# A change to a kernel

A Trainium2 kernel in raw Bass. Each change is traced through the code before it is run; then its result is given, and at the end why.

## The inputs

From the reference program:

~~~python
kernel_name = 'mk_perceiver_d4_seqx_r8_11f6d2'
~~~

The reference program's inputs, by name, type and shape:

~~~text
x: float32 [64, 32, 128]
ctx_1024: float32 [64, 257, 128]
mask_1xSxS2_ff0: float32 [1, 32, 257]
mask_BxS2_ik0: int32 [64, 257]
L0_xattn_kernel_q: float32 [1, 1, 128, 128]
L0_xattn_kernel_k: float32 [1, 1, 128, 128]
L0_xattn_kernel_v: float32 [1, 1, 128, 128]
L0_xattn_bias_q: float32 [128]
L0_xattn_bias_k: float32 [128]
L0_xattn_bias_v: float32 [128]
L0_attn_Wqkv: float32 [128, 384]
L0_attn_Wproj: float32 [128, 128]
L0_attn_cascade_w: float32 [15]
L0_ffn_centroids: float32 [8, 128]
L0_ffn_ln_g: float32 [8, 128]
L0_ffn_ln_b: float32 [8, 128]
L0_ffn_w1: float32 [8, 512, 128]
L0_ffn_b1: float32 [8, 512]
L0_ffn_w2: float32 [8, 128, 512]
L0_ffn_b2: float32 [8, 128]
L1_xattn_Wq: float32 [128, 1024]
L1_xattn_bq: float32 [1024]
L1_xattn_Wk: float32 [128, 1024]
L1_xattn_bk: float32 [1024]
L1_xattn_Wv: float32 [128, 1024]
L1_xattn_bv: float32 [1024]
L1_xattn_Wo: float32 [1024, 128]
L1_xattn_bo: float32 [128]
L1_attn_Wq: float32 [1024, 128]
L1_attn_Wk: float32 [1024, 128]
L1_attn_Wv: float32 [1024, 128]
L1_attn_Wa: float32 [1024, 128]
L1_attn_ba: float32 [1024]
L1_attn_Wb: float32 [16, 128]
L1_attn_bb: float32 [16]
L1_attn_Wg: float32 [16, 128]
L1_attn_bg: float32 [16]
L1_attn_WaR: float32 [1024, 128]
L1_attn_baR: float32 [1024]
L1_attn_Wo: float32 [128, 1024]
L1_attn_ln_w: float32 [128]
L1_attn_ln_b: float32 [128]
L1_ffn_weight: float32 [128, 128]
L1_ffn_bias: float32 [128]
L2_xattn_q_w: float32 [128, 128]
L2_xattn_q_b: float32 [128]
L2_xattn_k_w: float32 [128, 128]
L2_xattn_k_b: float32 [128]
L2_xattn_v_w: float32 [128, 128]
L2_xattn_v_b: float32 [128]
L2_attn_wq: float32 [128, 16, 64]
L2_attn_bq: float32 [16, 64]
L2_attn_wk: float32 [128, 16, 64]
L2_attn_bk: float32 [16, 64]
L2_attn_wv: float32 [128, 16, 64]
L2_attn_bv: float32 [16, 64]
L2_attn_wo: float32 [16, 64, 128]
L2_attn_bo: float32 [128]
L2_ffn_gate_w: float32 [16, 128]
L2_ffn_Wg: float32 [16, 512, 128]
L2_ffn_Wu: float32 [16, 512, 128]
L2_ffn_Wd: float32 [16, 128, 512]
L2_ffn_Sg: float32 [256, 128]
L2_ffn_Su: float32 [256, 128]
L2_ffn_Sd: float32 [128, 256]
L3_xattn_Wq: float32 [128, 128]
L3_xattn_bq: float32 [128]
L3_xattn_Aq: float32 [16, 128]
L3_xattn_Bq: float32 [128, 16]
L3_xattn_Wf: float32 [256, 128]
L3_xattn_bf: float32 [256]
L3_xattn_Af: float32 [16, 128]
L3_xattn_Bf: float32 [256, 16]
L3_xattn_Wp: float32 [128, 128]
L3_xattn_bp: float32 [128]
L3_xattn_Ap: float32 [16, 128]
L3_xattn_Bp: float32 [128, 16]
L3_attn_Wq: float32 [128, 128]
L3_attn_Wk: float32 [128, 128]
L3_attn_Wv: float32 [128, 128]
L3_attn_Wo: float32 [128, 128]
L3_ffn_Ws: float32 [8, 128]
L3_ffn_bs: float32 [8]
L3_ffn_W1: float32 [8, 128, 128]
L3_ffn_b1: float32 [8, 128]
L3_ffn_W2: float32 [8, 128, 128]
L3_ffn_b2: float32 [8, 128]
~~~

## The kernel

This version passes the check below. Parts that the changes do not touch are left out, as marked.

~~~python
from contextlib import ExitStack
import concourse.bass as bass
import numpy as np
from concourse import mybir
PHASES = (0, 1, 2, 3, 4, 5, 6, 7, 8, 9, 10, 11)
F32 = mybir.dt.float32
BF16 = mybir.dt.bfloat16
I32 = mybir.dt.int32
ALU = mybir.AluOpType
ACT = mybir.ActivationFunctionType
AX = mybir.AxisListType
ds = bass.ds
# ... lines 13 to 19 left out
NCH = N // CH
# ... lines 21 to 26 left out
for _name, _w in (("ident", 128), ("mean", 128), ("blk8", 128), ("blk64", 128), ("meanT", 128),
                  ("blk32", 128), ("hmask", H), ("hmask4", 4), ("causal", T), ("cos", T), ("sin", T), ("iota", H),
                  ("eps", 1), ("ones", 128), ("bits", 32)):
    CONST[_name] = (_at, _w)
    _at += _w
CW = _at
def constants():
    c = np.zeros((128, CW), np.float32)
    def put(name, a):
        o, w = CONST[name]
        c[:a.shape[0], o:o + w] = a
    p = np.arange(128)
    put("ident", np.eye(128, dtype=np.float32))
    put("mean", np.full((128, 128), 1.0 / D, np.float32))
    put("blk8", (p[:, None] // 8 == p[None] // 8).astype(np.float32))
    put("blk64", (p[:, None] // 64 == p[None] // 64).astype(np.float32))
    put("blk32", (p[:, None] // T == p[None] // T).astype(np.float32))
    put("meanT", (p[:, None] // T == p[None] // T).astype(np.float32) / T)
    put("hmask", (p[:, None] // 8 == np.arange(H)[None]).astype(np.float32))
    put("hmask4", (p[:, None] % 32 // 8 == np.arange(4)[None]).astype(np.float32))
    put("causal", np.where(np.arange(T)[None] > (p % T)[:, None], NEG, 0.0).astype(np.float32))
    hd = D // H
    inv = (np.float32(1.0) / np.float32(10000.0) ** (np.arange(0, hd, 2, dtype=np.float32) / np.float32(hd)))
    t = np.arange(T, dtype=np.float32)
    cos, sin = np.zeros((128, T), np.float32), np.zeros((128, T), np.float32)
    for h in range(H):
        f = t[:, None] * (inv * np.float32(10000.0 ** (h / H)))[None]
        cos[h * hd:(h + 1) * hd] = np.repeat(np.cos(f).T, 2, 0)
        s = np.repeat(np.sin(f).T, 2, 0)
        s[0::2] *= -1
        sin[h * hd:(h + 1) * hd] = s
    put("cos", cos)
    put("sin", sin)
    put("iota", np.tile(np.arange(H, dtype=np.float32), (128, 1)))
    put("eps", np.full((128, 1), LN_EPS, np.float32))
    put("ones", np.ones((128, 128), np.float32))
    put("bits", np.tile((2.0 ** np.arange(32)).astype(np.float32), (128, 1)))
    return c
class Steps:
    def __init__(self, eng, sem, i=0, per=0, base=0):
        self.eng, self.sem, self.i, self.per, self.base, self.n = eng, sem, i, per, base, 0
    def __call__(self, ins):
        ins.then_inc(self.sem, 1)
        self.n += 1
        self.eng.wait_ge(self.sem, self.i * self.per + self.base + self.n)
    def end(self):
        assert self.per == 0 or self.n == self.per, (self.n, self.per)
class Core:
    def __init__(self, nc, ctx, arr, out):
        self.nc, self.ctx, self.arr, self.out = nc, ctx, arr, out
        self.X = self.sb("X", [128, N])
        self.XN = self.sb("XN", [128, N])
        self.c = self.sb("consts", [128, CW])
        self.psum = ctx.enter_context(nc.psum_tensor("psum", [128, 8, 512], F32))
        self.ps = [self.psum[:, k, :] for k in range(8)]
        self.ln_calls = 0
    def sb(self, name, shape, dt=F32, ctx=None):
        return (ctx or self.ctx).enter_context(self.nc.sbuf_tensor(name, shape, dt))
    def sem(self, name):
        return self.nc.alloc_semaphore(name=name)
    def const(self, name, rows=128):
        o, w = CONST[name]
        return self.c[:rows, o:o + w]
def load_state(k):
    nc = k.nc
    state_in = k.sem("state_in")
    with nc.Block() as block:
        @block.sync
        def _(sp):
            sp.dma_start(k.X[:], k.arr["xT"]).then_inc(state_in, 16)
            sp.dma_start(k.c[:], k.arr["consts"]).then_inc(state_in, 16)
            sp.wait_ge(state_in, 32)
def store_state(k):
    nc = k.nc
    state_out = k.sem("state_out")
    with nc.Block() as block:
        @block.sync
        def _(sp):
            sp.dma_start(k.out, k.X[:]).then_inc(state_out, 16)
            sp.wait_ge(state_out, 16)
# ... lines 107 to 118 stand in the diff
            @block.sync
            def _(sp):
                loaded, pairs = weights
                for tile, name in pairs:
                    sp.dma_start(tile, k.arr[name]).then_inc(loaded, 16)
        @block.tensor
        def _(pe):
            for c in range(NCH):
                for j in range(per):
                    t = c * per + j
                    mm = nc.tensor.transpose(k.ps[c][:, j * 128:(j + 1) * 128], src[:, t * 128:(t + 1) * 128],
# ... lines 130 to 137 stand in the diff
        def _(act):
# ... lines 139 to 147 stand in the diff
                    nc.scalar.copy(d, k.ps[NCH + c][:]).then_inc(s["done"], 1)
# ... lines 149 to 156 stand in the diff
                dve.wait_ge(s["rows"], c + 1)
                for j in range(per):
                    ins = nc.vector.bn_stats(stats[:, c, j, :], k.ps[c][:, j * 128:(j + 1) * 128])
                ins.then_inc(s["stats"], 1)
                dve.wait_ge(s["stats"], c + 1)
                for j in range(per):
                    ins = nc.vector.bn_aggr(mv[:, c, j, :], stats[:, c, j, :])
                ins.then_inc(s["var"], 1)
            moments(0)
            moments(1)
            for c in range(NCH):
# ... lines 168 to 179 stand in the diff
    nc, ph, nm = k.nc, ExitStack(), "l0x_"
    s = {n: k.sem(nm + n) for n in ("pad", "bias", "q_mm", "q", "kp_mm", "kp", "v_mm", "v0", "v", "sc_mm", "sc",
                                    "turned", "o_mm", "x")}
    ctx_in = [k.sem(nm + f"ctx{j}") for j in range(2)]
    groups, width, third = B // 4, STRIP * 32, STRIP // 3
    with ph:
        wq, wk, wv = (k.sb(nm + n, [128, D], ctx=ph) for n in ("wq", "wk", "wv"))
        bcol = k.sb(nm + "bcol", [128, 2], ctx=ph)
        bqs = k.sb(nm + "bqs", [128, 1], ctx=ph)
        bv = k.sb(nm + "bv", [128, third, D], ctx=ph)
        mask = k.sb(nm + "mask", [128, S2], ctx=ph)
        q = k.sb(nm + "q", [128, N], ctx=ph)
        ctxT = k.sb(nm + "ctxT", [128, 2, 4, width], ctx=ph)
        kp = k.sb(nm + "kp", [128, 4, SP2], ctx=ph)
        v = k.sb(nm + "v", [128, 2, STRIP, D], ctx=ph)
        sc = k.sb(nm + "sc", [128, 2, width], ctx=ph)
        scT = k.sb(nm + "scT", [128, 2, STRIP, 32], ctx=ph)
        kp_ps, sc_ps, v_ps, o_ps = k.ps[0], k.ps[1], k.ps[2:4], k.ps[4:8]
        scale = float(1.0 / np.sqrt(np.float32(D)))
        weights = loads(k, "l0x_", ((wq[:], "L0_xattn_kernel_q"), (wk[:], "L0_xattn_kernel_k"),
                                         (wv[:], "L0_xattn_kernel_v"), (bcol[:], "l0x_bcol"), (bv[:], "l0x_bv"),
                                         (mask[:], "l0x_mask")))
        yield weights
        end_load(k, weights)
        block = ph.enter_context(nc.Block())
        @block.sync
        def _(sp):
            for g in range(groups):
                if g >= 2:
                    sp.wait_ge(s["v_mm"], 3 * (g - 1))
                sp.dma_start(ctxT[:, g % 2, :, :SP2],
                             k.arr["ctxT"][:, g * 4 * SP2:(g + 1) * 4 * SP2].rearrange("p (c m) -> p c m", c=4)
                             ).then_inc(ctx_in[g % 2], 16)
        @block.tensor
        def _(pe):
            def keys(g, c):
                t = 4 * g + c
                if c == 0:
                    pe.wait_ge(ctx_in[g % 2], (g // 2 + 1) * 16)
                if t > 0:
                    pe.wait_ge(s["kp"], t)
                nc.tensor.matmul(kp_ps[:, :SP2], wk[:], ctxT[:, g % 2, c, :SP2], start=True, stop=True
                                 ).then_inc(s["kp_mm"], 1)
            def values(g, m):
                t = 3 * g + m
                if t == 0:
                    pe.wait_ge(s["pad"], 1)
                if t >= 2:
                    pe.wait_ge(s["v0"], t - 1)
                for j in range(third):
                    at = (m * third + j) * 32
                    for c in range(4):
                        mm = nc.tensor.matmul(v_ps[t % 2][32 * c:32 * c + 32, j * D:(j + 1) * D],
                                              ctxT[:, g % 2, c, at:at + 32], wv[:], start=True, stop=True)
                mm.then_inc(s["v_mm"], 1)
            def score(g):
                pe.wait_ge(s["kp"], 4 * g + 4)
                if g > 0:
                    pe.wait_ge(s["sc"], g)
                for c in range(4):
                    at = (4 * g + c) * T
                    mm = nc.tensor.matmul(sc_ps[32 * c:32 * c + 32, :S2], q[:, at:at + T], kp[:, c, :S2], start=True,
                                          stop=True)
                mm.then_inc(s["sc_mm"], 1)
            def merge(g):
                pe.wait_ge(s["turned"], g + 1)
                pe.wait_ge(s["v"], 3 * g + 3)
                if g > 0:
                    pe.wait_ge(s["x"], g)
                for j in range(STRIP):
                    for c in range(4):
                        r = slice(32 * c, 32 * c + 32)
                        mm = nc.tensor.matmul(o_ps[c][:, :T], v[r, g % 2, j, :], scT[r, g % 2, j, :], start=(j == 0),
                                              stop=(j == STRIP - 1))
                mm.then_inc(s["o_mm"], 1)
            for c in range(NCH):
                nc.tensor.matmul(o_ps[c][:], wq[:], k.XN[:, c * CH:(c + 1) * CH], start=True, stop=True
                                 ).then_inc(s["q_mm"], 1)
            for g in range(groups):
                keys(g, 0)
                values(g, 0)
                keys(g, 1)
# ... lines 262 to 272 left out
        def _(act):
            def take_keys(g, c):
# ... lines 275 to 277 left out
                nc.scalar.activation(kp[:, c, :], kp_ps[:, :SP2], ACT.Relu, bias=bcol[:, 1:2]).then_inc(s["kp"], 1)
# ... lines 279 to 282 left out
            act.wait_ge(s["bias"], 1)
            for c in range(NCH):
                act.wait_ge(s["q_mm"], c + 1)
                nc.scalar.activation(q[:, c * CH:(c + 1) * CH], o_ps[c][:], ACT.Relu, bias=bqs[:], scale=scale
# ... lines 287 to 296 left out
        def _(dve):
# ... lines 298 to 324 left out
            nc.vector.tensor_scalar(bqs[:], bcol[:, 0:1], scale, None, ALU.mult).then_inc(s["bias"], 1)
# ... lines 326 to 333 left out
def small_scores(k, nm, w, scores, rotary, keys_from):
    nc, ph = k.nc, ExitStack()
    s = {n: k.sem(nm + n) for n in ("proj_mm", "low_mm", "low", "qk", "spread", "spread2", "sc_mm", "sc", "kept", "steps")}
    with ph:
# ... lines 338 to 343 left out
        def spread_batch(eng, t, b):
            at = (t * TB + b) * T
            return eng.tensor_tensor(spread[:, t % 2, b], q[:, at:at + T].unsqueeze(1).to_broadcast([128, H, T]),
                                     k.const("hmask").unsqueeze(2).to_broadcast([128, H, T]), ALU.mult)
# ... lines 348 to 399 left out
        def _(dve):
            dve.sem_inc(s["qk"], 1)
            dve.sem_inc(s["sc"], 2)
            cos, sin = (k.const(n).unsqueeze(1).to_broadcast([128, CH // T, T]) for n in ("cos", "sin"))
# ... lines 404 to 433 left out
def small_values(k, nm, w, attT, values_from, lora):
    nc, ph = k.nc, ExitStack()
    s = {n: k.sem(nm + n) for n in ("stage", "v_mm", "v", "low_mm", "low", "tile", "u_mm", "own", "o", "low2_mm", "low2",
                                    "out_mm", "x")}
    with ph:
# ... lines 439 to 463 left out
        def _(pe):
            with pe.Fori(0, NCH) as c:
# ... lines 466 to 469 left out
                for t in range(4):
# ... lines 471 to 473 left out
                    if lora:
                        nc.tensor.matmul(o_ap, low[:, 0, t * 128:(t + 1) * 128], w["Bv"], start=False, stop=False)
                        mm = nc.tensor.matmul(o_ap, k.const("ones", 1), w["bv"], start=False, stop=True)
# ... lines 477 to 496 left out
        def _(dve):
            dve.sem_inc(s["own"], 4)
            dve.sem_inc(s["x"], 1)
            with dve.Fori(0, NCH) as c:
                for t in range(4):
                    dve.wait_ge(s["u_mm"], c * 4 + (t + 1))
                    for b in range(TB):
                        nc.vector.tensor_tensor(own[:, t % 2, b], u_ps[b][:, :128].rearrange("p (h q) -> p h q", h=4),
                                                k.const("hmask4").unsqueeze(2).to_broadcast([128, 4, T]),
# ... lines 506 to 517 left out
def loads(k, nm, pairs):
    return k.sem(nm + "loaded"), pairs
# ... lines 520 to 525 left out
def l0_attn(k):
    nc, ph = k.nc, ExitStack()
    s = {n: k.sem("l0a_" + n) for n in ("bias_mm", "shifted", "exp", "att", "turned", "kept", "steps")}
    with ph:
# ... lines 530 to 540 left out
        with ExitStack() as st:
            NT = N // 128
# ... lines 543 to 549 left out
            def _(pe):
                with pe.Fori(0, H) as h:
                    pe.wait_ge(s["att"], h + 1)
                    nc.tensor.matmul(k.ps[0][:], k.const("meanT"), att[:].rearrange("p n s -> p (n s)"), start=True,
# ... lines 554 to 567 left out
            def _(dve):
                nc.vector.memset(att[:], 0.0).then_inc(s["att"], 1)
                with dve.Fori(0, H) as h:
                    step = Steps(dve, s["steps"], h, 5)
                    dve.wait_ge(s["bias_mm"], h + 1)
                    step(nc.vector.scalar_tensor_tensor(
                        out=a[:], in0=bias_ps, scalar=cw[:, ds(h, 1)],
                        in1=k.const("causal").unsqueeze(1).to_broadcast([128, NT, T]), op0=ALU.mult, op1=ALU.add))
# ... lines 576 to 579 left out
                    nc.vector.tensor_tensor(a[:], a[:], bc(mx), ALU.subtract).then_inc(s["shifted"], 1)
# ... lines 581 to 589 left out
def l3_xattn(k):
    nc, ph = k.nc, ExitStack()
    s = {n: k.sem("l3x_" + n) for n in ("shifted", "exp", "att", "turned", "kept", "steps")}
    with ph:
# ... lines 594 to 608 left out
        w.update(bq=bcol[:, 0:1], bk=bcol[:, 1:2], bp=bcol[:, 2:3], bv=bv[:])
        small_scores(k, "l3xs_", w, scores, False, head)
        with ExitStack() as st:
# ... lines 612 to 631 left out
            def _(dve):
                with dve.Fori(0, N // 256) as i:
                    step = Steps(dve, s["steps"], i, 8)
                    for j in range(2):
                        step(nc.vector.scalar_tensor_tensor(
                            out=a[:, j], in0=scores[:, ds(i * 2 + j, 1)].rearrange("p o h s -> p (o h) s"),
                            scalar=float((D // H) ** -0.5),
                            in1=k.const("causal").unsqueeze(1).to_broadcast([128, H, T]), op0=ALU.mult, op1=ALU.add))
                        step(nc.vector.tensor_reduce(mx[:, j], a[:, j], AX.X, ALU.max))
                        nc.vector.tensor_tensor(a[:, j], a[:, j], bc(mx[:, j]), ALU.subtract).then_inc(s["shifted"], 1)
# ... lines 642 to 651 left out
NT = N // 128
def add_normed(k, nm):
    nc, done = k.nc, k.sem(nm + "residual")
    with nc.Block() as block:
        @block.vector
        def _(dve):
            nc.vector.tensor_tensor(k.X[:], k.X[:], k.XN[:], ALU.add).then_inc(done, 1)
            dve.wait_ge(done, 1)
def routed_experts(k, nm, e, f4, gated):
    nc, ph, cap = k.nc, ExitStack(), 256
# ... lines 662 to 666 left out
    names = ("in", "fill", "gate_mm", "row_mm", "ssum", "pick", "pick0", "hot", "rank_mm", "steps", "stats", "var", "std",
             "row", "place", "which", "w_idx", "xt_mm", "xe", "up_mm", "h", "y_mm", "y0", "y", "own", "own_i", "turn_mm", "x",
             "resid")
    s = {n: k.sem(nm + n) for n in names}
    sent, put = k.sem(nm + "sent"), [k.sem(nm + f"put{j}") for j in range(2)]
    w_in = [k.sem(nm + f"w_in{j}") for j in range(nw)]
    x_in = [k.sem(nm + f"x_in{j}") for j in range(2)]
    back = [k.sem(nm + f"back{j}") for j in range(NCH)]
    xtab = nc.dram_tensor(nm + "xtab", (tiles * cap, row), F32, kind="Internal").ap()
    ytab = nc.dram_tensor(nm + "ytab", (N + tiles * cap, D), F32, kind="Internal").ap()
    with ph:
        sb = lambda n, shape, dt=F32: k.sb(nm + n, shape, dt, ctx=ph)
# ... lines 679 to 685 left out
        before, each, base = sb("before", [128, e, NT + 1]), sb("each", [128, e, NT]), sb("base", [128, e, NT])
        num, need, ends = sb("num", [128, e, 1]), sb("need", [128, e, e]), sb("ends", [128, e + 1])
        nt, shift, one = sb("nt", [128, e]), sb("shift", [128, e]), sb("one", [128, e * NT])
        which, wide = sb("which", [128, tiles]), sb("wide", [128, tiles, e])
        pos_i, w_i, own_i = sb("pos_i", [128, NT], I32), sb("w_i", [128, tiles], I32), sb("own_i", [128, 2 * halves], I32)
        stats, mv, std = sb("stats", [128, NT, 6]), sb("mv", [128, NT, 2]), sb("std", [128, NT])
# ... lines 692 to 722 left out
        def _(pe):
            def turn(j):
# ... lines 725 to 727 left out
                for i in range(halves):
                    mm = nc.tensor.transpose(k.ps[j % 2][:, i * 128:(i + 1) * 128], xin[:, j % 2, i, :D], k.const("ident"))
# ... lines 730 to 754 left out
            for t in range(NT):
                mm = nc.tensor.transpose(k.ps[1 + t // 4][:, (t % 4) * 128:(t % 4 + 1) * 128],
                                         k.XN[:, t * 128:(t + 1) * 128], k.const("ident"))
# ... lines 758 to 762 left out
            nc.tensor.matmul(k.ps[5][:, NT * e:2 * NT * e], k.const("ones"), flat, start=True, stop=True
# ... lines 764 to 774 left out
            for c in range(NCH):
# ... lines 776 to 780 left out
                for t in range(4 * c, 4 * c + 4):
                    mm = nc.tensor.transpose(k.ps[c][:, (t % 4) * 128:(t % 4 + 1) * 128], res[:, t, :], k.const("ident"))
                mm.then_inc(s["turn_mm"], 1)
        @block.scalar
        def _(act):
            if gated:
                act.wait_ge(s["pick0"], 1)
                nc.scalar.activation(sig[:], p[:], ACT.Sigmoid).then_inc(s["ssum"], 1)
                for t in range(NT):
                    if t % 4 == 0:
                        act.wait_ge(s["var"], t // 4 + 1)
                        nc.scalar.activation(std[:, t:t + 4], mv[:, t:t + 4, 1], ACT.Sqrt, bias=k.const("eps")
                                             ).then_inc(s["std"], 1)
# ... lines 794 to 796 left out
            for j in range(tiles):
                act.wait_ge(w_in[j % nw], fetched(j))
                for f in range(f4):
# ... lines 800 to 803 left out
                    nc.scalar.activation(h[:, j % 2, f, :], k.ps[2 + u % 4][:, (f % 2) * cap:(f % 2 + 1) * cap], ACT.Relu,
                                         bias=w[:, j % nw, ob1 + f:ob1 + f + 1]).then_inc(s["h"], 1)
        @block.vector
        def _(dve):
            step = Steps(dve, s["steps"])
            vc, tt = nc.vector, nc.vector.tensor_tensor
            iota = k.const("iota")[:, :e].unsqueeze(1).to_broadcast([128, NT, e])
# ... lines 811 to 822 left out
            else:
                step(tt(p[:], logits, bs[:].unsqueeze(1).to_broadcast([128, NT, e]), ALU.add))
                step(vc.tensor_reduce(mx[:], p[:], AX.X, ALU.max))
                tt(p[:], p[:], bc(mx[:]), ALU.subtract).then_inc(s["pick0"], 1)
# ... lines 827 to 849 left out
            step(tt(base[:], base[:], each[:], ALU.subtract))
# ... lines 851 to 854 left out
            step(tt(shift[:], ends[:, :e], base[:, :, 0], ALU.subtract))
# ... lines 856 to 865 left out
            step(tt(rank[:], rank[:], shift[:].unsqueeze(1).to_broadcast([128, NT, e]), ALU.add))
# ... lines 867 to 870 left out
            def moments(c):
                dve.wait_ge(s["row_mm"], c + 1)
                for t in range(4 * c, 4 * c + 4):
                    ins = vc.bn_stats(stats[:, t, :], rows_ps(t))
                ins.then_inc(s["stats"], 1)
                dve.wait_ge(s["stats"], c + 1)
                for t in range(4 * c, 4 * c + 4):
                    ins = vc.bn_aggr(mv[:, t, :], stats[:, t, :])
                ins.then_inc(s["var"], 1)
            if gated:
                moments(0)
                for c in range(NCH):
                    if c + 1 < NCH:
                        moments(c + 1)
                    dve.wait_ge(s["std"], c + 1)
                    step(vc.reciprocal(std[:, 4 * c:4 * c + 4], std[:, 4 * c:4 * c + 4]))
                    for t in range(4 * c, 4 * c + 4):
                        vc.tensor_scalar(xrow[:, t, :D], rows_ps(t), mv[:, t, 0:1], std[:, t:t + 1], ALU.subtract,
# ... lines 889 to 960 left out
def l2_ffn(k):
    yield None
    nc, ph, e, cap = k.nc, ExitStack(), 16, N * 2 // 16
    per, halves, nw, row, fc = 128 // e, cap // 128, 5, D + e, 4
    span = N // per
# ... lines 966 to 970 left out
    s = {n: k.sem("l2f_" + n) for n in names}
    w_in = [k.sem(f"l2f_w_in{j}") for j in range(nw)]
    got = [k.sem(f"l2f_got{j}") for j in range(3)]
    put = [k.sem(f"l2f_put{j}") for j in range(2)]
    back = [k.sem(f"l2f_back{j}") for j in range(NCH)]
    tab = nc.dram_tensor("l2f_tab", (N, row), F32, kind="Internal").ap()
    acc = [nc.dram_tensor(f"l2f_acc{j}", (N, D), F32, kind="Internal").ap() for j in range(2)]
    with ph:
        sb = lambda n, shape, dt=F32: k.sb("l2f_" + n, shape, dt, ctx=ph)
# ... lines 980 to 1010 left out
        def _(sp):
# ... lines 1012 to 1023 left out
            for j in range(per):
                sp.dma_start(spread[j:128:per, :], rep[j:128:per, j * span:(j + 1) * span]).then_inc(s["spread"], 16)
# ... lines 1026 to 1037 left out
        def _(pe):
# ... lines 1039 to 1056 left out
            def places(ex):
                if ex >= 1:
                    pe.wait_ge(s["cbs"], ex)
                for j in range(per):
                    r = ex * per + j
# ... lines 1062 to 1074 left out
            def turn(ex):
# ... lines 1076 to 1078 left out
                for j in range(halves):
                    mm = nc.tensor.transpose(unit_ps[ex * 5 % 3][:, j * 128:(j + 1) * 128], xg[:, ex % 3, j, :D],
                                             k.const("ident"))
# ... lines 1082 to 1106 left out
            for t in range(NT):
                mm = nc.tensor.transpose(k.ps[1 + t // 4][:, (t % 4) * 128:(t % 4 + 1) * 128],
                                         k.XN[:, t * 128:(t + 1) * 128], k.const("ident"))
                if t % 4 == 3:
                    mm.then_inc(s["row_mm"], 1)
            for t in range(NT):
                if t % 4 == 0:
                    pe.wait_ge(s["prep"], t // 4 + 1)
                mm = nc.tensor.transpose(k.ps[(5 + t // 4) % 8][:, (t % 4) * 128:(t % 4 + 1) * 128], prep[:, t, :],
                                         k.const("ident"))
# ... lines 1117 to 1121 left out
            for r in range(rounds):
                shared(r)
                pe.wait_ge(s["flag"], r + 1)
                nc.tensor.matmul(k.ps[1][:, r:r + 1], k.const("blk8"), flag[:], start=True, stop=True
# ... lines 1126 to 1128 left out
            nc.tensor.matmul(k.ps[1][:, 16:17], k.const("blk8"), gcnt[:], start=True, stop=False)
# ... lines 1130 to 1154 left out
            for c in range(NCH):
                pe.wait_ge(s["sums"], c + 1)
                for t in range(4 * c, 4 * c + 4):
                    mm = nc.tensor.transpose(k.ps[c][:, (t % 4) * 128:(t % 4 + 1) * 128], sums[:, 0, t, :],
                                             k.const("ident"))
                mm.then_inc(s["turn_mm"], 1)
        @block.scalar
        def _(act):
# ... lines 1163 to 1170 left out
            def high(ex):
# ... lines 1172 to 1178 left out
                nc.scalar.activation(junk2[:], cbs[:, ex % 2, :], ACT.Relu, bias=slot1, scale=-1.0, accum_out=count[:, 1, ex:ex + 1]
# ... lines 1180 to 1187 left out
            for c in range(NCH):
                nc.scalar.copy(prep[:, c * 4:(c + 1) * 4, :].rearrange("p t (e j) -> p t e j", j=per),
                               p[:, c * 4:(c + 1) * 4, :].unsqueeze(3).to_broadcast([128, 4, e, per])
# ... lines 1191 to 1208 left out
        def _(dve):
# ... lines 1210 to 1246 left out
            nc.vector.tensor_copy(hot[:], k.const("ident"))
# ... lines 1248 to 1252 left out
            nc.vector.tensor_tensor(p, logits, bc(mx), ALU.subtract).then_inc(s["sm_in"], 1)
# ... lines 1254 to 1259 left out
            for r in range(rounds):
# ... lines 1261 to 1267 left out
                step(nc.vector.tensor_scalar(bit[:], k.ps[1][:, r:r + 1], 1.0, float(1 << (3 * (rounds - 1 - r))),
                                             ALU.subtract, ALU.mult))
                step(nc.vector.tensor_tensor(thr[:], thr[:], bit[:], ALU.bitwise_or))
            t = thr[:].bitcast(F32)
            dve.wait_ge(s["spread"], per * 16)
# ... lines 1273 to 1345 left out
def l1_ffn(k):
    nc, ph = k.nc, ExitStack()
    magic = 1.5 * 2.0 ** 23
    s = {n: k.sem("l1f_" + n) for n in ("wq", "w_mm", "wT", "src", "tok_mm", "steps", "xq", "xqT_mm", "xqT", "out_mm",
                                        "out", "turn_mm", "x")}
    with ph:
        wt = k.sb("l1f_wt", [128, D], ctx=ph)
        bias = k.sb("l1f_bias", [128, 1], ctx=ph)
# ... lines 1354 to 1358 left out
        weights = loads(k, "l1f_", ((wt[:], "L1_ffn_weight"), (bias[:], "l1f_bias")))
# ... lines 1360 to 1365 left out
        def rounded(step, out, v):
            step(nc.vector.tensor_scalar(v, v, magic, None, ALU.add))
            step(nc.vector.tensor_scalar(v, v, magic, None, ALU.subtract))
            return nc.vector.tensor_scalar(out, v, 127.0, -128.0, ALU.min, ALU.max)
        @block.vector
        def _(dve):
            step = Steps(dve, s["wq"])
            step(nc.vector.tensor_copy(identb[:], k.const("ident")))
# ... lines 1374 to 1378 left out
            with dve.Fori(0, NCH) as c:
# ... lines 1380 to 1389 left out
                step(nc.vector.tensor_scalar(tmp[:], k.ps[3][:], wsc[:, 0:1], bias[:], ALU.mult, ALU.add))
# ... lines 1391 to 1394 left out
        def _(pe):
            pe.wait_ge(s["wq"], 8)
            nc.tensor.transpose(xqT_ps[:, :D], wqb[:], identb[:]).then_inc(s["w_mm"], 1)
            with pe.Fori(0, NCH) as c:
                pe.wait_ge(s["src"], c + 1)
                for t in range(4):
                    ins = nc.tensor.transpose(k.ps[0][:, t * 128:(t + 1) * 128], src[:, t * 128:(t + 1) * 128],
                                              k.const("ident"))
# ... lines 1403 to 1414 left out
                for t in range(4):
                    ins = nc.tensor.transpose(k.ps[3][:, t * 128:(t + 1) * 128], y[:, t * 128:(t + 1) * 128],
                                              k.const("ident"))
# ... lines 1418 to 1428 left out
def l2_attn(k):
    nc, ph, hp, w2 = k.nc, ExitStack(), H // 2, 1024
    s = {n: k.sem("l2a_" + n) for n in ("src", "v_mm", "v", "p_mm", "neg", "exp", "relu", "phi", "a_mm", "a", "y_mm", "rec",
                                        "quot", "turn_mm", "ones", "y", "o_mm", "x", "steps")}
    with ph:
# ... lines 1434 to 1451 left out
        def _(pe):
            with pe.Fori(0, NCH) as c:
# ... lines 1454 to 1461 left out
                for n in range(hp + 4):
# ... lines 1463 to 1470 left out
                    if 0 <= m < hp:
# ... lines 1472 to 1475 left out
                        for h in range(2):
                            r = slice(h * 64, h * 64 + 64)
                            for t in range(4):
                                cols = slice(t * 128, t * 128 + 128)
                                mm = nc.tensor.matmul(a_ps[h][:, cols], phi[r, m % 2, 1, cols], phi[r, m % 2, 0, cols],
# ... lines 1481 to 1493 left out
                    if 0 <= m < hp:
                        pe.wait_ge(s["quot"], c * 16 + (m * 2 + 4))
                        pe.wait_ge(s["y"], c * 8 + (m + 1))
                        for t in range(4):
                            mm = nc.tensor.transpose(turn_ps[:, t * 128:(t + 1) * 128],
                                                     quot[:, m % 2, t].rearrange("p h d -> p (h d)"), k.const("ident"))
# ... lines 1500 to 1508 left out
        def _(act):
            act.sem_inc(s["relu"], 2)
            with act.Fori(0, NCH) as c:
                act.wait_ge(s["x"], c + 1)
                nc.scalar.copy(src[:], k.XN[:, ds(c * CH, CH)]).then_inc(s["src"], 1)
                for n in range(hp + 3):
                    for j in range(2 if n < hp else 0):
# ... lines 1516 to 1518 left out
                        nc.scalar.activation(pos[:, n % 2, j, :], p_ps[j][:], ACT.Relu,
                                             bias=(bq, bk)[j][:, n:n + 1]).then_inc(s["relu"], 1)
# ... lines 1521 to 1536 left out
        def _(dve):
# ... lines 1538 to 1541 left out
            blk = k.const("blk32").unsqueeze(1).to_broadcast([128, 4, 128])
# ... lines 1543 to 1583 left out
def l3_attn(k):
    nc, ph = k.nc, ExitStack()
    s = {n: k.sem("l3a_" + n) for n in ("src", "p_mm", "neg", "exp", "relu", "phi", "v", "kv_mm", "kv", "y_mm", "rec", "y",
                                        "o_mm", "x", "steps")}
    with ph:
# ... lines 1589 to 1612 left out
                def out(n):
                    pe.wait_ge(s["kv"], c * 16 + (n + 5))
                    for j, bank in enumerate((num_ps, den_ps)):
                        ins = nc.tensor.matmul(bank[:, n * T:(n + 1) * T], kv[:, n % 4, j * D:(j + 1) * D],
                                               phi[:, 0, n * T:(n + 1) * T], start=True, stop=True)
                    ins.then_inc(s["y_mm"], 1)
# ... lines 1619 to 1646 left out
        def _(dve):
# ... lines 1648 to 1651 left out
            blk = k.const("blk8").unsqueeze(1).to_broadcast([128, 2, D])
# ... lines 1653 to 1675 left out
def l1_xattn(k):
    nc, ph, hp = k.nc, ExitStack(), H // 2
    with ph:
        wqk, wvo = (k.sb("l1x_" + n, [128, H, D], ctx=ph) for n in ("wqk", "wvo"))
        bqk, bo = k.sb("l1x_bqk", [128, H], ctx=ph), k.sb("l1x_bo", [128, 2], ctx=ph)
        with ExitStack() as st:
            s = {n: k.sem("l1x_" + n) for n in ("w_mm", "w", "b_mm", "b")}
# ... lines 1683 to 1722 left out
def strip_attention(k, nm, wqk, bqk, wvo, bo, ph):
    nc = k.nc
    s = {n: k.sem(nm + n) for n in ("q_mm", "qx", "s_mm", "mx", "exp", "rec", "norm", "pt", "u_mm", "u", "o_mm", "x",
                                    "pad")}
    keys_in, vals_in = ([k.sem(nm + f"{n}{j}") for j in range(2)] for n in ("keys_in", "vals_in"))
# ... lines 1728 to 1735 left out
    cols = lambda g: slice(g * 128, g * 128 + 128)
    with nc.Block() as block:
# ... lines 1738 to 1749 left out
        def _(pe):
            def project(g, r):
# ... lines 1752 to 1757 left out
                for h in range(4):
                    mm = nc.tensor.matmul(m_ps[:, h * 128:(h + 1) * 128], wqk[:, 4 * r + h, :], k.XN[:, cols(g)],
# ... lines 1760 to 1808 left out
        def _(act):
            def exp(g, n):
# ... lines 1811 to 1814 left out
                nc.scalar.activation(p[:, t % 4, :S2], s_ps[t % 3][:, :S2], ACT.Exp, bias=col[:, 0, t % 4:t % 4 + 1],
# ... lines 1816 to 1830 left out
        def _(dve):
# ... lines 1832 to 1842 left out
            def inverse(t):
                dve.wait_ge(s["exp"], t + 1)
                nc.vector.reciprocal(col[:, 2, t % 4:t % 4 + 1], col[:, 1, t % 4:t % 4 + 1]).then_inc(s["rec"], 1)
# ... lines 1846 to 1851 left out
            def result(g):
                dve.wait_ge(s["o_mm"], g + 1)
                x = k.X[:, cols(g)]
# ... lines 1855 to 1860 left out
            for t in range(last + 2):
                if t < last:
                    maximum(t)
                if 1 <= t <= last:
                    inverse(t - 1)
# ... lines 1866 to 1879 left out
def l2_xattn(k):
    yield None
    nc, ph, nm = k.nc, ExitStack(), "l2x_"
    names = ("w", "q_mm", "q", "qx", "k_mm", "v_mm", "keys", "vals", "mask", "table", "s_mm", "mx", "exp", "rec", "lane",
             "t_mm", "pt0", "pt1", "u_mm", "own", "sum", "o", "x", "pad")
    s = {n: k.sem(nm + n) for n in names}
    ctx_in, mask_in = ([k.sem(nm + f"{n}{j}") for j in range(2)] for n in ("ctx_in", "mask_in"))
    table = nc.dram_tensor("l2x_table", (1, B * SP2), BF16, kind="Internal").ap()
    turns = B // 2
    with ph:
# ... lines 1890 to 1933 left out
        def _(pool):
            pool.wait_ge(s["q"], NCH)
            with pool.Fori(0, turns) as i:
                for l in range(2):
                    pool.wait_ge(s["s_mm"], i * 8 + (l * 4 + 4))
                    nc.gpsimd.tensor_tensor(qx[:, l], q[:, ds((i * 2 + l) * T, T)].unsqueeze(1).to_broadcast([128, 4, T]),
                                            k.const("hmask4").unsqueeze(2).to_broadcast([128, 4, T]), ALU.mult
                                            ).then_inc(s["qx"], 1)
        @block.tensor
        def _(pe):
# ... lines 1944 to 1974 left out
            def turn(i, l, j):
# ... lines 1976 to 1980 left out
                for c in range(NKC):
                    mm = nc.tensor.transpose(t_ps[j % 2][:KC, c * 128:(c + 1) * 128], p[:, j, c * KC:(c + 1) * KC],
                                             k.const("ident"))
# ... lines 1984 to 2030 left out
        def _(act):
# ... lines 2032 to 2035 left out
            def take_keys(i, l):
# ... lines 2037 to 2039 left out
                nc.scalar.activation(keys[:, sl, :], k_ps[:, :SP2], ACT.Identity, bias=b[:, 1:2]).then_inc(s["keys"], 1)
# ... lines 2041 to 2045 left out
            def exp(i, l, j):
# ... lines 2047 to 2051 left out
                nc.scalar.activation(p[:, j, :S2], s_ps[j][:, :S2], ACT.Exp, bias=top[:, l % 2, j:j + 1],
# ... lines 2053 to 2073 left out
        def _(dve):
# ... lines 2075 to 2095 left out
            def results(i, l):
                g = i * 2 + l
                dve.wait_ge(s["u_mm"], g + 3)
                nc.vector.tensor_tensor(own[:, l], u_ps[:, :128].rearrange("p (h q) -> p h q", h=4),
                                        k.const("hmask4").unsqueeze(2).to_broadcast([128, 4, T]), ALU.mult
# ... lines 2101 to 2129 left out
def l1_attn(k):
    nc, ph, hp = k.nc, ExitStack(), H // 2
# ... lines 2132 to 2136 left out
    s = {n: k.sem("l1d_" + n) for n in names}
    with ph:
        sb = lambda n, shape, dt=F32: k.sb("l1d_" + n, shape, dt, ctx=ph)
# ... lines 2140 to 2158 left out
        cols = sb("cols", [128, 2, 2, 1024])
# ... lines 2160 to 2165 left out
        kk, ksq = (cols[:, n, 0, :].rearrange("p (h t) -> p h t", h=hp) for n in range(2))
# ... lines 2167 to 2176 left out
        row = lambda rows, f, m: rows[:, :, 16 * f:16 * f + 16].rearrange("p g (n m) -> p g n m", m=m)
        last = lambda x, m: x[:, :, :, m - 1:m].to_broadcast([128, 32, 16 // m, m])
        ones = lambda m: k.const("ones")[:, 0:1].unsqueeze(2).unsqueeze(3).to_broadcast([128, 32, 16 // m, m])
# ... lines 2180 to 2182 left out
        def _(act):
            copy = nc.scalar.copy
            def project(i):
# ... lines 2186 to 2199 left out
                for n, x in enumerate((a, ar)):
                    for p in range(hp):
                        if p % 4 == 0:
                            act.wait_ge(s["pj_mm"], i * 8 + (5 + 2 * n + p // 4))
                        nc.scalar.activation(x[:, p * 128:(p + 1) * 128],
                                             k.ps[6 - 2 * n + p // 4][:, (p % 4) * 128:(p % 4 + 1) * 128], ACT.Sigmoid,
                                             bias=abias[:, n, p:p + 1]).then_inc(s["gate"], 1)
                act.wait_ge(s["nb_mm"], i + 1)
                for j in range(2):
                    nc.scalar.activation(small[:H, 1 + j, :], k.ps[6][:H, j * 128:(j + 1) * 128], ACT.Sigmoid,
                                         bias=bgcol[:, j:j + 1]).then_inc(s["bg"], 1)
                nc.scalar.activation(nrm, k.ps[7][:H, :128], ACT.Sqrt).then_inc(s["nrm"], 1)
            def widen(i):
                act.wait_ge(s["mS"], i * 5 + 5)
                act.wait_ge(s["mR"], i * 5 + 5)
                for b in range(TB):
                    rows, c = slice(b * T, b * T + T), slice(b * T, b * T + T)
                    up = slice(b * T + T // 2, b * T + T)
                    copy(wideM[rows, 0:2, :, c], ms[rows, :, 1:3, :].rearrange("p h f t -> p f h t")).then_inc(s["wideM"], 1)
                    copy(wideM[rows, 2, :, c], mr[rows, :, 1, :]).then_inc(s["wideM"], 1)
                    copy(wideM[rows, 3:5, :, up], ll[rows]).then_inc(s["wideM"], 1)
                act.wait_ge(s["back"], i + 1)
                for b in range(TB):
                    rows = slice(b * T, b * T + T)
                    copy(wideX[rows, :, b * T:b * T + T], kc[rows, :T * T].rearrange("p (t c) -> p c t", t=T)
                         ).then_inc(s["wideX"], 1)
            def chain(i):
                def out(mm, dst, bank, done):
                    for j in range(2):
                        act.wait_ge(s[mm], i * 2 + (j + 1))
                        copy(dst[:, j * 512:(j + 1) * 512], k.ps[bank + j][:]).then_inc(s[done], 1)
# ... lines 2231 to 2250 left out
        def _(pe):
# ... lines 2252 to 2281 left out
            def fill(bank0, key, rows, w, sem, banks=1):
                pe.sem_inc(s["ready"], 1)
                per = hp // banks
                for e in range(hp):
                    for b in range(TB):
                        for pr in range(2):
                            rr = slice(64 * pr, 64 * pr + 64)
                            mm = nc.tensor.matmul(k.ps[bank0 + pr + e // per * 2][b * T:b * T + T,
                                                                                  e % per * w:(e % per + 1) * w],
                                                  key[rr, e * 128 + b * T:e * 128 + b * T + T],
                                                  rows[rr, e * TB + b, :], start=True, stop=True)
                mm.then_inc(sem, 1)
            def fill_s(i, lv):
# ... lines 2295 to 2302 left out
                else:
                    fill(0, cols[:, 0, lv % 2], row_s[lv % 2], 48, s["mS_mm"])
            def fill_r(i, lv):
# ... lines 2306 to 2312 left out
                else:
                    fill(2, cols[:, 1, lv % 2], row_r[lv % 2], 32, s["mR_mm"])
# ... lines 2315 to 2382 left out
        def _(pool):
            tt = nc.gpsimd.tensor_tensor
            with pool.Fori(0, NT) as i:
# ... lines 2386 to 2388 left out
                for lv in range(LEVELS):
# ... lines 2390 to 2393 left out
                    if lv >= 1:
                        step(tt(half(g32(cols[:, 1, buf]), 0), half(g32(kg), 0), half(g32(sxr[:]), 0), ALU.mult))
# ... lines 2396 to 2408 left out
        def _(dve):
            tt, vc = nc.vector.tensor_tensor, nc.vector
            for x in (wideM, wideX, ms, mr, ll, cols, small):
# ... lines 2412 to 2428 left out
            def rows(i, lv, step):
# ... lines 2430 to 2434 left out
                if lv >= 1:
                    step(tt(half(g32(cols[:, 0, buf]), 0), half(g32(kb), 0), half(sx_, 0), ALU.mult))
# ... lines 2437 to 2515 left out
            def minus(i, mm, dst, base, done):
                for j in range(2):
                    dve.wait_ge(s[mm], i * 2 + (j + 1))
                    c = slice(j * 512, j * 512 + 512)
                    tt(dst[:, c], base[:, c], k.ps[6 + j][:], ALU.subtract).then_inc(s[done], 1)
# ... lines 2521 to 2535 left out
            def levels(i, step):
                rows(i, 0, step)
                for lv in range(LEVELS):
                    if lv + 1 < LEVELS:
                        rows(i, lv + 1, step)
# ... lines 2541 to 2553 left out
            def inverse(i, step):
                for j, mat in enumerate((ms, mr)):
                    step(vc.tensor_copy(kc[:, :T * T].rearrange("p (t c) -> p c t", t=T)[:, j * H:(j + 1) * H, :], mat[:, :, 0, :]))
                step(vc.transpose(lt[:, :T * T], kc[:, :T * T]))
                step(vc.tensor_scalar(xi[:, :T * T], lt[:, :T * T], -1.0, None, ALU.mult))
                step(vc.memset(xi[:, 0:T * T:T + 1], 1.0))
                for m in (2, 4, 8):
                    nb, lb, xb = T // (2 * m), blocks(lt, m), blocks(xi, m)
                    lo, hi = slice(0, m), slice(m, 2 * m)
                    t5 = tmp[:, :nb * m * m * m].rearrange("p (n r c k) -> p n r c k", n=nb, r=m, c=m)
                    w4 = wmat[:, :m * m].rearrange("p (r c) -> p r c", r=m) if m == 8 else \
                        wmat[:, :nb * m * m].rearrange("p (n r c) -> p n r c", n=nb, r=m)
                    if m == 8:
                        for n in range(nb):
                            t4 = t5[:, 0]
                            left = lambda x: x.unsqueeze(2).to_broadcast([128, m, m, m])
                            right = lambda x: x.rearrange("p k c -> p c k").unsqueeze(1).to_broadcast([128, m, m, m])
                            step(tt(t4, left(lb[:, n, hi, lo]), right(xb[:, n, lo, lo]), ALU.mult))
                            step(vc.tensor_reduce(w4, t4, AX.X, ALU.add))
                            step(tt(t4, left(xb[:, n, hi, hi]), right(w4), ALU.mult))
                            step(vc.tensor_reduce(xb[:, n, hi, lo], t4, AX.X, ALU.add, negate=True))
                        continue
                    flat = tmp[:, :nb * m * m * m].rearrange("p (x k) -> p x k", k=m)
                    right = lambda x: x.rearrange("p n k c -> p n c k")
                    left = lambda x, r: x[:, :, r:r + 1, :].to_broadcast([128, nb, m, m])
                    for r in range(m):
                        step(tt(t5[:, :, r], left(lb[:, :, hi, lo], r), right(xb[:, :, lo, lo]), ALU.mult))
                    step(vc.tensor_reduce(wmat[:, :nb * m * m], flat, AX.X, ALU.add))
                    for r in range(m):
                        step(tt(t5[:, :, r], left(xb[:, :, hi, hi], r), right(w4), ALU.mult))
                    step(vc.tensor_reduce(wmat[:, :nb * m * m], flat, AX.X, ALU.add, negate=True))
                    step(vc.tensor_copy(xb[:, :, hi, lo], w4))
                vc.transpose(kc[:, :T * T], xi[:, :T * T]).then_inc(s["back"], 1)
            def body(i):
                step = Steps(dve, s["dve"], i, DELTA_STEPS_DVE)
                levels(i, step)
                inverse(i, step)
# ... lines 2591 to 2603 left out
    ctx = ExitStack()
# ... lines 2605 to 2616 left out
def laid_out(a):
    f = lambda v: np.ascontiguousarray(v)
    ctx = a["ctx_1024"]
# ... lines 2620 to 2641 left out
    def expert_pack(up, down, cols):
        e, d, ff = down.shape
        return f(np.concatenate([u.transpose(0, 2, 1) for u in up]
                                + [down.transpose(0, 2, 1).reshape(e, ff // 128, 128, d).transpose(0, 2, 1, 3)
                                   .reshape(e, 128, ff)] + cols, 2))
    G = lambda n: a["L0_ffn_" + n]
    def routed_pack(w1, w2, b1, b2, cols):
        e, ff = b1.shape
        return f(np.concatenate([w1, w2.reshape(e, ff // 128, 128, D).transpose(0, 2, 1, 3).reshape(e, 128, ff),
                                 np.repeat(b2[:, None], 128, 1), b1.reshape(e, ff // 128, 128).transpose(0, 2, 1)]
                                + [c[:, :, None] for c in cols], 2).reshape(e * 128, -1))
# ... lines 2653 to 2689 left out
    rows, cols = np.arange(128)[:, None], np.arange(T)[None]
    r["l2x_pick"] = f(np.concatenate([rows // T == cols // 8, rows % T == cols], 1).astype(np.float32))
# ... lines 2692 to 2733 left out
~~~

## The check

Each version is built for the chip and then run in the instruction-level simulator with its race detector on. The run must end, and the outputs must be finite and agree with the reference within bounds. A version can fail by a data race, a semaphore race, a deadlock, NaN or inf, wrong values, a read of memory that it has not written, or a refusal by the build. The simulator fills memory that was never written with NaN and refuses most reads of bytes that still belong to an earlier tile.

## Change 1, to the kernel above

~~~diff
--- before.py
+++ after.py
@@ -107,12 +107,12 @@
 def layer_norm(k, src, dst, affine=None, weights=None):
     nc, ph = k.nc, ExitStack()
     call, k.ln_calls = k.ln_calls, k.ln_calls + 1
-    s = {n: k.sem(f"ln{call}_{n}") for n in ("rows", "stats", "var", "std", "rstd", "scaled", "cols", "done")}
+    s = {n: k.sem(f"ln{call}_{n}") for n in ("rows", "stats", "var", "std", "rstd", "shift", "left", "right", "cols", "done")}
     per = CH // 128
     with ph:
         stats = k.sb(f"ln_stats{call}", [128, NCH, per, 6], ctx=ph)
         mv = k.sb(f"ln_mv{call}", [128, NCH, per, 2], ctx=ph)
-        std, rstd = (k.sb(f"ln_{n}{call}", [128, NCH, per], ctx=ph) for n in ("std", "rstd"))
+        std, rstd, shift = (k.sb(f"ln_{n}{call}", [128, NCH, per], ctx=ph) for n in ("std", "rstd", "shift"))
         xn = k.sb(f"ln_xn{call}", [128, 2, per, 128], ctx=ph)
         block = ph.enter_context(nc.Block())
         if weights:
@@ -130,8 +130,11 @@
                                              k.const("ident"))
                 mm.then_inc(s["rows"], 1)
             for c in range(NCH):
-                pe.wait_ge(s["scaled"], c + 1)
                 for j in range(per):
+                    if j == 0:
+                        pe.wait_ge(s["left"], c + 1)
+                    if j == per // 2:
+                        pe.wait_ge(s["right"], c + 1)
                     mm = nc.tensor.transpose(k.ps[NCH + c][:, j * 128:(j + 1) * 128], xn[:, c % 2, j, :], k.const("ident"))
                 mm.then_inc(s["cols"], 1)
         @block.scalar
@@ -139,9 +142,15 @@
             def root(c):
                 act.wait_ge(s["var"], c + 1)
                 nc.scalar.activation(std[:, c, :], mv[:, c, :, 1], ACT.Sqrt, bias=k.const("eps")).then_inc(s["std"], 1)
-            root(0)
-            root(1)
-            for c in range(NCH):
+            def right_half(c):
+                act.wait_ge(s["shift"], c + 1)
+                if c >= 2:
+                    act.wait_ge(s["cols"], c - 1)
+                for j in range(per // 2, per):
+                    ins = nc.scalar.activation(xn[:, c % 2, j, :], k.ps[c][:, j * 128:(j + 1) * 128], ACT.Identity,
+                                               bias=shift[:, c, j:j + 1], scale=rstd[:, c, j:j + 1])
+                ins.then_inc(s["right"], 1)
+            def out(c):
                 d = dst[:, c * CH:(c + 1) * CH]
                 act.wait_ge(s["cols"], c + 1)
                 if affine is None:
@@ -149,8 +158,15 @@
                 else:
                     nc.scalar.activation(d, k.ps[NCH + c][:], ACT.Identity, bias=affine[1], scale=affine[0]
                                          ).then_inc(s["done"], 1)
+            root(0)
+            root(1)
+            for c in range(NCH):
+                right_half(c)
+                if c > 0:
+                    out(c - 1)
                 if c + 2 < NCH:
                     root(c + 2)
+            out(NCH - 1)
         @block.vector
         def _(dve):
             def moments(c):
@@ -168,12 +184,14 @@
                 dve.wait_ge(s["std"], c + 1)
                 nc.vector.reciprocal(rstd[:, c, :], std[:, c, :]).then_inc(s["rstd"], 1)
                 dve.wait_ge(s["rstd"], c + 1)
+                nc.vector.scalar_tensor_tensor(shift[:, c, :], mv[:, c, :, 0], -1.0, rstd[:, c, :], ALU.mult, ALU.mult
+                                               ).then_inc(s["shift"], 1)
                 if c >= 2:
                     dve.wait_ge(s["cols"], c - 1)
-                for j in range(per):
+                for j in range(per // 2):
                     ins = nc.vector.tensor_scalar(xn[:, c % 2, j, :], k.ps[c][:, j * 128:(j + 1) * 128],
                                                   mv[:, c, j, 0:1], rstd[:, c, j:j + 1], ALU.subtract, ALU.mult)
-                ins.then_inc(s["scaled"], 1)
+                ins.then_inc(s["left"], 1)
                 if c + 2 < NCH:
                     moments(c + 2)
 def l0_xattn(k):
~~~

### Trace

1. The hunks, in order.
 - Semaphores: "scaled" goes; "shift", "left" and "right" come. A new SBUF tile `shift` [128, NCH, per] stands beside `std` and `rstd`.
 - PE: the single wait on "scaled" becomes a wait on "left" at j == 0 and one on "right" at j == per // 2, before the transposes of `xn` into bank NCH + c.
 - ACT: new `right_half(c)` reads `k.ps[c]` for the upper j, reads `shift` and `rstd`, and writes `xn[:, c % 2, j, :]`. The old copy-out body becomes `out(c)`.
 - ACT loop: right_half(c), out(c - 1), root(c + 2), with out(NCH - 1) at the end.
 - DVE: a new `scalar_tensor_tensor` writes `shift`. The normalising loop shrinks to j < per // 2 and increments "left".

2. Sizes. The definitions of N and CH are left out. `k.ps` has 8 banks of 512 fp32, and banks c and NCH + c are both used whole. With CH = 512, per = 4 and each bank holds four 128-column blocks. NCH is taken as 4, which the eight banks and `moments(0)`, `moments(1)` fit. `shift` then costs 4 * 4 * 4 = 64 bytes a partition, too little to matter. There are two more semaphores per call; how semaphores are recycled between phases is in lines left out, so nothing can be concluded there.

3. Is the arithmetic the same? DVE computes (x - mean) * rstd for j = 0, 1. ACT computes Identity(rstd * x + shift), with shift = (mean * -1.0) * rstd. These agree up to rounding. ScalarE applies scale and bias as [128, 1] operands before the function, as the Trainium skill's ScalarE page states. `shift[:, c, j:j + 1]` and `rstd[:, c, j:j + 1]` are such operands in SBUF. Identity is already used with a column bias in this kernel. The positional order of `scalar_tensor_tensor` (out, in0, scalar, in1, op0, op1) matches the keyword order used in `l0_attn`. Values close.

4. Who writes the new operands before ACT reads them? DVE increments "rstd", waits `dve.wait_ge(s["rstd"], c + 1)`, then computes `shift` and increments "shift". ACT waits `act.wait_ge(s["shift"], c + 1)`, so both `shift` and `rstd` have landed. `mv` is written by bn_aggr with "var" on its last instruction. `root(c)` waits for "var", and DVE waits for "std" before the reciprocal, so the `mv` read is ordered too. The PE writes of bank c reach ACT through rows, stats, var, std, rstd and shift. This closes.

5. Are the `xn` slots safe? For c = 0 and 1 they are first used. At c = 2, slot 0 is rewritten by DVE after "cols" >= 1 and by ACT after `act.wait_ge(s["cols"], c - 1)`, also 1, when the transposes of chunk 0 are done. At c = 3 both wait for 2. The two halves are disjoint in j: DVE has 0 and 1, ACT has 2 and 3. PE reads j = 0, 1 after left >= c + 1 and j = 2, 3 after right >= c + 1. No unwritten read follows.

6. Can the reordered ACT queue lock? The queue is root 0, root 1, right 0, root 2, right 1, out 0, root 3, right 2, out 1, right 3, out 2, out 3.
 - right 0 needs shift 1, which needs std 1 from root 0.
 - root 2 needs var 3, from moments(2) at the end of DVE trip 0. DVE trip 0 needs no ACT work beyond root 0.
 - right 1 needs shift 2, hence std 2, already issued.
 - out 0 needs cols 1, hence left 1 and right 1, both behind it.
 - root 3 needs var 4, from DVE trip 1.
 - right 2 needs shift 3 (std 3 from root 2) and cols 1; right 3 needs cols 2, and PE chunk 1 needs left 2 and right 2, both earlier.
 - out 3 needs cols 4.
 Every wait points backwards. No deadlock.

7. Are the new semaphores clean? "shift" and "left" are raised only by DVE and "right" only by ACT, each once per chunk to 4. PE waits on left and right for 1, 2, 3, 4 in order. No wait can be met by a foreign increment.

8. Do ACT and DVE meet in a PSUM bank? In the version before, only DVE read `k.ps[c]`, and ACT read only `k.ps[NCH + c]`. Now, after `.then_inc(s["shift"], 1)` for c = 0, DVE goes straight on, with no wait at c < 2, to `nc.vector.tensor_scalar(xn[:, c % 2, j, :], k.ps[c][:, j * 128:(j + 1) * 128], ...)` for columns 0 to 255 of bank 0. The same increment lets ACT pass and start `nc.scalar.activation(xn[:, c % 2, j, :], k.ps[c][...])` on columns 256 to 511 of bank 0. Both cover all 128 partitions, so all four quadrants.

9. Does anything order the two? ACT does not wait for "left", and DVE does not wait for "right". The only link is "shift", raised before either read. For c = 2 and 3 both also wait for "cols" c - 1, which again releases both rather than ordering them. The same overlap therefore recurs at each of the four chunks.

10. Do disjoint columns and read-only access excuse it? The Trainium skill's PSUM page says they do not. Two different engines on one bank and quadrant at once raise PSUM_COLLISION, with ScalarE read against VectorE read and disjoint columns both included, and the readers mostly get wrong data. Its guard is by bank and quadrant, not by address. What stays open is whether the simulator's detector counts two reads as a conflict; byte-wise the ranges do not overlap and neither access writes.

11. The other bank pairs. DVE `moments(c + 2)` reads bank c + 2 while ACT is still in right_half(c) or in out(c - 1), bank NCH + c - 1: different banks. PE writes bank NCH + c while ACT copies bank NCH + c - 1: also different. `out(c)` waits for cols c + 1, after PE's last write there. Only bank c is shared.

12. Weighing. Arithmetic, slot reuse, semaphore counts and queue order all close. The one fault found is the unordered ScalarE and VectorE reading of bank c, released by the same "shift" increment and met already at c = 0 of the first layer norm. It would be met first, as a PSUM bank conflict. The remaining doubt is that both accesses are reads of disjoint columns, which a detector tracking only writes would let pass. The forecast is a conflict report, held moderately.

Verdict before the run: it fails with a data race (chance of passing: 41 in 100).

### Result

The version failed with a data race.

~~~text
PsumBankConflict: PSUM bank conflict (core 0): Activation READ(psum) and the earlier DVE READ(psum) both use PSUM bank 0, partitions 0-31, and nothing orders them: the earlier instruction is DVE instruction #20 and engine Activation is only synchronized with DVE instructions through #18.
Prior Instruction I-177 : DVE TensorScalarPtr out=[dt.float32@ln_xn0_set+128:[[1024, 128], [1, 128]]] in=[dt.float32@psum_set+128:[[4096, 128], [1, 128]], dt.float32@ln_mv0_set+2:[[32, 128], [1, 1]], dt.float32@ln_rstd0_set+1:[[16, 128], [1, 1]]] op0=AluOpType.subtract reverse0=False op1=AluOpType.mult reverse1=False apply_transpose=False is_tensor_scalar_addr=False is_scalar_tensor_tensor=False is_tensor_tensor_scan=False negate_second_output=False  update:S[ln0_left]++1
Current Instruction I-125 : ACT Activation wait:S[ln0_shift]>=1 out=[dt.float32@ln_xn0_set+256:[[1024, 128], [1, 128]]] in=[dt.float32@psum_set+256:[[4096, 128], [1, 128]], dt.float32@ln_shift0_set+2:[[16, 128], [1, 1]], dt.float32@ln_rstd0_set+2:[[16, 128], [1, 1]], 0] func=ActivationFunctionType.Identity 
~~~

## Trying a fix

Steps 8 to 10 found this fault. DVE #20, I-177, is the `xn` write for j = 1 reading bank 0; Activation I-125 is j = 2, and `ln0_shift` >= 1 synchronizes it only through DVE #18. `right_half` needs `left` at c + 1 too.

~~~diff
--- before.py
+++ after.py
@@ -145,4 +145,5 @@
             def right_half(c):
                 act.wait_ge(s["shift"], c + 1)
+                act.wait_ge(s["left"], c + 1)
                 if c >= 2:
                     act.wait_ge(s["cols"], c - 1)
~~~

"left" rises on the last DVE read of bank c, and DVE does not touch that bank again, so both engines' reads are ordered for all four chunks. DVE reaches "left" c + 1 needing only earlier ACT work, namely std c + 1 and cols c - 1, so no cycle appears. ACT still normalises the upper half. The remaining risk is a hidden fault in left-out lines or rounding from the scale and bias form. Chance of passing: 93 in 100.

The patched version passed the check.

The run confirms that ordering the two readers of bank c through "left" satisfies the check; the patched version was not run on a chip. The patch cures the fault and adds only that order. It gives up the overlap of the two halves of one chunk and keeps the split between the engines. The forecast's "earlier ACT work, namely std c + 1 and cols c - 1" is loose on one point: PE raises "cols", after ACT's "right" c - 1.

## Why change 1 failed

The rule is in the message and in the Trainium skill's PSUM page: two engines on one bank and quadrant at once collide, reads against reads included, and disjoint columns do not help. Before the change only DVE read `k.ps[c]` once PE had written it.

A chip could give wrong results as well, where the two reads overlap in time: the page measures PSUM_COLLISION and mostly wrong data for overlapping ScalarE and VectorE reads. This kernel itself was not run on one.

The trace in hindsight. Steps 8 to 10 decided it, and they hold. The result settles the doubt in step 10: the detector counts two reads of disjoint columns as a conflict. Step 2 took `NCH` = 4 and `per` = 4 with the definitions left out; the printed strides agree (16 elements for `rstd`, 32 for `mv`), and so does the count of 18 DVE instructions up to `shift`. The recurrence at the later chunks in step 9 follows from the code but was not seen in a run, since the check stopped at bank 0; the patched version orders those chunks by the same line. Step 2's remark on semaphore recycling rested on left-out lines and was rightly left open.

To carry over. When two of TensorE, ScalarE and VectorE access the same PSUM bank and quadrant, check that something orders the two accesses, even where both only read and their columns are disjoint.
